# A change to a kernel

A Trainium2 kernel in raw Bass. Each change is traced through the code before it is run; then its result is given, and at the end why.

## The inputs

From the reference program:

~~~python
kernel_name = 'mk_gnn_resnorm_d2_gnn_r8_3cdf98'
~~~

The reference program's inputs, by name, type and shape:

~~~text
x: float32 [12500, 256]
src: int32 [200000]
dst: int32 [200000]
edge_type_64: int32 [200000]
L0_gnn_query_emb: float32 [256]
L0_gnn_Wq: float32 [256, 256]
L0_gnn_bq: float32 [256]
L0_gnn_Wk: float32 [256, 256]
L0_gnn_bk: float32 [256]
L0_gnn_Wv: float32 [256, 256]
L0_gnn_bv: float32 [256]
L0_gnn_rel_w: float32 [64, 64]
L0_gnn_Wo: float32 [256, 256]
L0_gnn_bo: float32 [256]
L0_gnn_gamma: float32 [256]
L0_gnn_beta: float32 [256]
L1_gnn_W1: float32 [256, 256]
L1_gnn_b1: float32 [256]
L1_gnn_W2: float32 [256, 256]
L1_gnn_b2: float32 [256]
L1_gnn_wa1: float32 [256]
L1_gnn_ba1: float32 [1]
L1_gnn_wa2: float32 [256]
L1_gnn_ba2: float32 [1]
~~~

## The kernel

This version passes the check below. Parts that the changes do not touch are left out, as marked.

~~~python
import concourse.bass as bass
from concourse import mybir
from contextlib import ExitStack
fp32 = mybir.dt.float32
bf16 = mybir.dt.bfloat16
i32 = mybir.dt.int32
ALU = mybir.AluOpType
ACT = mybir.ActivationFunctionType
AX = mybir.AxisListType
P = 128
N = 12500
E = 200000
D = 256
H = 4
DH = D // H
R = 64
NB = -(-N // P)
LAST_ROWS = N - (NB - 1) * P
T = -(-E // P)
U = 4
# ... lines 21 to 28 left out
G = -(-(T + NB - 1) // TURN) * V
QUARTER = G // 4
S = G * U
BANKS = -(-S // 512)
C = S // P
AW = D + H
XW = D + 4
LOGN = 18
FREE = 11
F = (1 << LOGN) // P
NODE_BITS = 14
NODE_MASK = (1 << NODE_BITS) - 1
KEY_BIAS = 1 << 30
PAD_NODE = NB * P - 1
EPS = 1e-5
LOWEST = -1.0e30
assert S % P == 0 and C * P >= T and PAD_NODE >= N and PAD_NODE < (1 << NODE_BITS) and NB <= P
def plan_merges():
    plan, turn, now = [], 1, sum(range(1, FREE + 1)) % 2
    for k in range(FREE + 1, LOGN + 1):
        plan.append((turn, now))
        between = k - FREE
        turn += 6 + 4 + (2 * (between - 2) + 4 if between > 1 else 0)
        plan.append((turn - 4, between % 2))
        turn += 4 + 2 * FREE
        now = FREE % 2
    return plan, turn, now
MERGES, MERGED_AT, MERGED_IN = plan_merges()
class Serial:
    def __init__(self, eng, sem, per_loop=0):
        self.eng, self.sem, self.per_loop, self.n, self.turn = eng, sem, per_loop, 0, 0
    def __call__(self, ins):
        self.n += 1
        ins.then_inc(self.sem, 1)
        self.eng.wait_ge(self.sem, self.turn + self.n)
    def enter(self, i, per_turn):
        self.turn, self.start, self.per = i * per_turn, self.n, per_turn
    def leave(self, turns):
        assert self.n - self.start == self.per, (self.n, self.start, self.per)
        self.n, self.turn = self.start + self.per * turns, 0
def block_pairs(eng, body):
    body(0, 0)
    body(1, 1)
    with eng.Fori(1, NB // 2 - 1) as i:
        body(2 * i, 0)
        body(2 * i + 1, 1)
    body(NB - 2, 0)
    body(NB - 1, 1)
def split_exactly(pool, step, numbers, parts, rest):
    step(pool.tensor_copy(parts[0], numbers))
    step(pool.tensor_tensor(rest, numbers, parts[0], ALU.subtract))
    step(pool.tensor_copy(parts[1], rest))
    step(pool.tensor_tensor(rest, rest, parts[1], ALU.subtract))
    step(pool.tensor_copy(parts[2], rest))
def early(b, n=2):
    return isinstance(b, int) and b < n
def skewed(eng, stages, step=None):
    deepest = max(lag for lag, _ in stages)
    first = -(-(deepest + 4) // 4) * 4
    last = first + (NB - 1 - first) // 4 * 4
    def turn(i, w):
        for lag, stage in stages:
            if not isinstance(i, int) or 0 <= i - lag < NB:
# ... lines 92 to 94 left out
    with eng.Fori(first // 4, last // 4) as i:
# ... lines 96 to 101 left out
    for i in range(last, NB + deepest):
        turn(i, i % 4)
def rows_of(b):
    return LAST_ROWS if isinstance(b, int) and b == NB - 1 else P
def blocks_of(nc, eng, places, g):
    at = (g % QUARTER) * U
    return nc.values_load_multi_w_load_instructions(
        places[g // QUARTER * 32:g // QUARTER * 32 + 1, at:at + U], engines=[eng.engine], min_val=0, max_val=NB - 1,
        skip_runtime_bounds_check_because="the merged order of tiles and blocks ends at the last block")[1]
def gnn_kernel(nc, x, src, dst, edge_type, query, wq, bq, wk, bk, wv, bv, rel_w, wo, bo, gamma, beta,
               w1, b1, w2, b2, wa1, ba1, wa2, ba2, out):
    with ExitStack() as ctx:
        def sb(name, shape, dt=fp32):
            return ctx.enter_context(nc.sbuf_tensor(name, shape, dt))
        def dram(name, shape, dt=fp32):
            return nc.dram_tensor(name, shape, dt, kind="Internal").ap()
        t = {"spent": []}
        t["kv_rows"] = dram("kv_rows", (N, 2 * D))
        t["v_edges"] = dram("v_edges", (S * P, D))
        t["x1_rows"] = dram("x1_rows", (N, D))
        t["xj_rows"] = dram("xj_rows", (N, XW))
        t["what_rows"] = dram("what_rows", (2, S, P), bf16)
        t["local0_in"] = dram("local0_in", (P, S))
        t["sorted_keys"] = dram("sorted_keys", (1 << LOGN,), i32)
        t["node_tab"] = sb("node_tab", [P, NB * AW])
        t["ident"] = sb("ident", [P, P])
        t["ident_h"] = sb("ident_h", [P, P], bf16)
        t["iota"] = sb("iota", [P, P])
        t["ones"] = sb("ones", [P, P])
        t["ones_h"] = sb("ones_h", [P, P], bf16)
        t["other0"] = sb("other0", [P, S], i32)
        t["places0"] = sb("places0", [P, S // 4], i32)
        t["score"] = sb("score", [P, S * H])
        t["a1_tab"] = sb("a1_tab", [P, NB])
        t["x"], t["src"], t["dst"], t["edge_type"], t["out"] = x, src, dst, edge_type, out
        with ExitStack() as layer0:
            t["keys"] = [layer0.enter_context(nc.sbuf_tensor(f"keys{u}", [P, F], i32)) for u in range(2)]
            t["two_signs"] = layer0.enter_context(nc.sbuf_tensor("two_signs", [P, 8], fp32))
            t["local0"] = t["keys"][0][:, 0:S].bitcast(fp32)
            project(nc, t, query, wq, bq, wk, bk, wv, bv)
            build_steps(nc, t, 0)
            edge_scores(nc, t, rel_w)
            softmax_numerators(nc, t)
            aggregate(nc, t)
        t["other1"] = sb("other1", [P, S], i32)
        t["local1"] = sb("local1", [P, S])
        t["places1"] = sb("places1", [P, S // 4], i32)
        build_steps(nc, t, 1)
        update_nodes(nc, t, wo, bo, gamma, beta, w1, b1, w2, b2, wa1, ba1, wa2, ba2)
        attend(nc, t)
        finish(nc, t)
def project(nc, t, query, wq, bq, wk, bk, wv, bv):
    x, tab, ident, ones = t["x"], t["node_tab"], t["ident"], t["ones"]
# ... lines 155 to 324 stand in the diff
            return ctx.enter_context(nc.sbuf_tensor(f"{name}_{layer}", shape, dt))
        def sem(name):
            t["spent"].append(ctx.enter_context(nc.semaphore(f"{name}_{layer}")))
            return t["spent"][-1]
        names = (("dst", "src", "edge_type"), ("key",))[layer]
        other, places = t[f"other{layer}"], t[f"places{layer}"]
        local = t["local1"] if layer else sb("local_made", [P, S])
        raw = {n: t["score"][:, k * S:(k + 1) * S].bitcast(i32).rearrange("q (c e) -> q c e", e=P) for k, n in enumerate(names)}
        node = sb("sorted_src", [P, C, P], i32) if layer else raw["dst"]
        arrays = [node, raw["key"]] if layer else [node, raw["src"], raw["edge_type"]]
        last_block = sb("last_block", [P, C], i32)
        partition = sb("partition", [P, 2])
        iota_p = sb("iota_p", [P, P])
        tile_end = sb("tile_end", [P, C, 2])
        block_row = sb("block_row", [P, C, P])
        before = sb("before", [P, C, 2, P], bf16)
        hit = sb("hit", [P, C, 2, P])
        what = None if layer else sb("what", [P, 2, S], bf16)
        turned_what = None if layer else sb("turned_what", [P, 2, C, P], bf16)
        ps_tile = ctx.enter_context(nc.psum_tensor(f"ps_tile_{layer}", [P, BANKS * 4, P], fp32))
        ps_val = [ctx.enter_context(nc.psum_tensor(f"ps_val{k}_{layer}", [P, 4, P], fp32)) for k in range(BANKS)]
        pads_set, edges_in, pool_step, dve_step = sem("tile_pads"), sem("edges_in"), sem("steps_pool_step"), sem("steps_dve_step")
        ids_set, before_ready, tile_ready, far_ready = sem("ids_set"), sem("before_ready"), sem("tile_ready"), sem("far_ready")
        tile_left = sem("tile_left")
        hit_ready, val_ready = sem("hit_ready"), sem("val_ready")
        val_left = [sem(f"val_left{k}") for k in range(BANKS)]
        nodes_set, what_turned, what_copied, stored = sem("nodes_set"), sem("what_turned"), sem("what_copied"), sem("steps_stored")
        ps_what = ps_tile[:, :, :].rearrange("p c s -> p (c s)").bitcast(bf16).rearrange("p (n c e) -> p n c e", n=2, e=P)
        fills = [(v, range(j * 4, min(C, j * 4 + 4))) for j in range(BANKS) for v in range(len(arrays))]
        full_c = T // P
        full_q = E // P - full_c * P
        rest = E - (full_c * P + full_q) * P
        loads = 1 if layer else 3 * 3
        block = ctx.enter_context(nc.Block())
        @block.sync
        def _(sp):
            if layer:
                sp.dma_start(raw["key"][:, :, :], t["sorted_keys"][0:C * P * P].rearrange("(c q e) -> q c e", q=P, e=P))\
                    .then_inc(edges_in, 16)
                sp.wait_ge(edges_in, 16)
                return
            sp.wait_ge(pads_set, 1)
# ... lines 367 to 380 left out
        def _(pool):
            step = Serial(pool, pool_step)
            if layer == 0:
                for n, pad in zip(names, (PAD_NODE, 0, 0)):
                    step(nc.gpsimd.memset(raw[n][:, full_c:C, :], pad))
                pool.sem_inc(pads_set, 1)
            step(nc.gpsimd.iota(iota_p[:, :], [[1, P]], base=P, channel_multiplier=0,
                                allow_small_or_imprecise_dtypes=True))
            step(nc.gpsimd.iota(partition[:, :], [[P, 2]], base=0, channel_multiplier=1,
                                allow_small_or_imprecise_dtypes=True))
            step(nc.gpsimd.memset(tile_end[:, 0, 0:1], -1.0))
            pool.sem_inc(ids_set, 1)
        @block.scalar
        def _(act):
# ... lines 395 to 398 left out
            for n, (v, chunks) in enumerate(fills):
# ... lines 400 to 411 left out
        def _(dve):
            step = Serial(dve, dve_step)
            dve.wait_ge(ids_set, 1)
            dve.wait_ge(edges_in, loads * 16)
            if layer:
                step(dve.tensor_scalar(node[:, :, :], raw["key"][:, :, :], NODE_BITS, NODE_MASK,
                                       ALU.logical_shift_right, ALU.bitwise_and))
            step(dve.tensor_scalar(last_block[:, :], node[:, :, P - 1], 7, None, ALU.logical_shift_right))
            step(dve.tensor_scalar(tile_end[:, :, 1], last_block[:, :], partition[:, 0:1], None, ALU.add))
            step(dve.tensor_scalar(tile_end[:, 1:C, 0], tile_end[:, 0:C - 1, 1], -float(P), None, ALU.add))
# ... lines 422 to 425 left out
            if layer:
                step(dve.tensor_scalar(raw["key"][:, :, :], raw["key"][:, :, :], NODE_MASK, None, ALU.bitwise_and))
# ... lines 428 to 431 left out
            dve.sem_inc(hit_ready, 1)
            step(dve.tensor_tensor(block_row[:, :, :], iota_p[:, :].unsqueeze(1).broadcast_to([P, C, P]), ps_tile[:, 0:C, :],
                                   ALU.subtract))
            dve.sem_inc(tile_left, 1)
# ... lines 436 to 439 left out
            for n, (v, chunks) in enumerate(fills):
                if v == 0:
                    dve.wait_ge(val_ready, n + 1)
                    dve.scalar_tensor_tensor(local[:, chunks[0] * P:(chunks[-1] + 1) * P].rearrange("p (c s) -> p c s", s=P),
                                             block_row[:, chunks[0]:chunks[-1] + 1, :], -float(P),
                                             ps_val[n % BANKS][:, 0:len(chunks), :], ALU.mult, ALU.add).then_inc(val_left[n % BANKS], 1)
            for k in range(BANKS):
                dve.wait_ge(val_left[k], len(range(k, len(fills), BANKS)))
            if layer == 0:
                step(dve.tensor_scalar(what[:, 0, :], local[:, :], -1.0, float(P), ALU.max, ALU.min))
                dve.sem_inc(nodes_set, 1)
        @block.tensor
        def _(pe):
            pe.wait_ge(before_ready, 1)
            for j in range(BANKS):
                chunks = range(j * 4, min(C, j * 4 + 4))
                for k in range(2):
                    last = nc.tensor.matmul(ps_tile[:, chunks[0]:chunks[-1] + 1, :], t["ones_h"][:, :],
# ... lines 458 to 462 left out
            for n, (v, chunks) in enumerate(fills):
# ... lines 464 to 471 left out
            if layer == 0:
                pe.wait_ge(tile_left, 1)
                pe.wait_ge(nodes_set, 1)
                for n in range(2):
                    for c in range(C):
                        last = nc.tensor.transpose(ps_what[:, n, c, :], what[:, n, c * P:(c + 1) * P], t["ident_h"][:, :])
                    last.then_inc(what_turned, 1)
def edge_scores(nc, t, rel_w):
    with ExitStack() as ctx:
        def sb(name, shape, dt=fp32):
            return ctx.enter_context(nc.sbuf_tensor(name, shape, dt))
        def pb(name, shape, dt=fp32):
            return ctx.enter_context(nc.psum_tensor(name, shape, dt))
        def sem(name):
            t["spent"].append(ctx.enter_context(nc.semaphore(name)))
            return t["spent"][-1]
        rel_in = sb("rel_in", [R, DH])
        rel_02 = sb("rel_02", [R, DH])
# ... lines 490 to 493 left out
        ps_q = [pb(f"ps_q{u}", [P, U, D]) for u in range(2)]
        ps_rel = [pb(f"ps_rel{u}", [P, U, DH]) for u in range(2)]
        weights_in, rel_ready = sem("rel_in_sem"), sem("rel_ready")
        rows_in, rows_used = [nc.alloc_semaphore(name=f"s_rows_in{u}") for u in range(KV_RING)], sem("s_rows_used")
# ... lines 498 to 500 left out
        keys, two_signs, ident = t["keys"], t["two_signs"], t["ident"]
        pair = [keys[0][:, :].bitcast(fp32), keys[1][:, :].bitcast(fp32)]
        ps_flip = pb("ps_flip", [P, 2, 512])
# ... lines 504 to 507 left out
        def _(sp):
            sp.dma_start(rel_in[:, :], rel_w).then_inc(weights_in, 16)
            def spread(g):
                if g >= SPREAD:
                    sp.wait_ge(hot_ready, g - SPREAD + 1)
                sp.dma_start(apart[g % SPREAD][:, :, :, :].rearrange("p n k e -> p n (k e)"),
                             t["what_rows"][:, g * U:(g + 1) * U, :].rearrange("n k e -> n (k e)").partition_broadcast(P))\
# ... lines 515 to 517 left out
            for g in range(G):
                if g + SPREAD - 1 < G:
                    spread(g + SPREAD - 1)
                if g == MERGED_AT + 4:
                    sp.wait_ge(merged, 1)
                    sp.dma_start(t["sorted_keys"].rearrange("(p f) -> p f", f=F), keys[MERGED_IN][:, :]).then_inc(keys_out, 16)
# ... lines 524 to 533 left out
        def _(pool):
            nc.gpsimd.iota(minus_p[:, :], [[1, 1]], base=0, channel_multiplier=-1,
                           allow_small_or_imprecise_dtypes=True).then_inc(minus_ready, 1)
            for g in range(G):
# ... lines 538 to 540 left out
                for k in range(U):
                    pool.indirect_dma_start(out=rows[g % KV_RING][:, k, :], out_offset=None, in_=t["kv_rows"],
                                            in_offset=bass.IndirectOffsetOnAxis(ap=t["other0"][:, g * U + k:g * U + k + 1], axis=0))\
                        .then_inc(rows_in[g % KV_RING], 16)
        @block.scalar
        def _(act):
            act.wait_ge(weights_in, 16)
            nc.scalar.mul(rel_02[:, :], rel_in[:, :], 0.2).then_inc(rel_ready, 1)
            act.wait_ge(minus_ready, 1)
            for g in range(G):
                act.wait_ge(spread_in[g % SPREAD], 16 * (g // SPREAD + 1))
                nc.scalar.activation(apart[g % SPREAD][:, :, :, :], apart[g % SPREAD][:, :, :, :], ACT.Abs,
                                     bias=minus_p[:, 0:1]).then_inc(apart_ready, 1)
# ... lines 554 to 556 left out
                nc.scalar.activation(hot[g % 2][:, :, :, :], apart[g % SPREAD][:, :, :, :], ACT.Relu,
                                     scale=-1.0, bias=t["ones"][:, 0:1]).then_inc(hot_ready, 1)
                for f, (at, _) in enumerate(MERGES):
                    q = g - at - 4
                    if 0 <= q < 4:
                        act.wait_ge(flipped, 4 * f + q + 1)
                        nc.scalar.copy(pair[0][:, q * 512:(q + 1) * 512], ps_flip[:, q % 2, :]).then_inc(flip_copied, 1)
        @block.vector
        def _(dve):
            def halves(now, distance, first, end):
                return (z[:, first:end].rearrange("p (n two d) -> p n two d", two=2, d=distance) for z in (pair[now], pair[1 - now]))
            def merge():
                flips, done, now = 0, 0, MERGES[0][1]
                for k in range(FREE + 1, LOGN + 1):
                    for q in range(4):
                        v = pair[now][:, q * F // 4:(q + 1) * F // 4]
                        if done:
                            dve.wait_ge(exchanged, done)
                        dve.tensor_scalar(v, v, two_signs[:, k - FREE - 1:k - FREE], None, ALU.mult).then_inc(to_flip, 1)
                        yield
                    yield
                    yield
                    now = 0
                    for j in range(k - FREE - 1, -1, -1):
                        parts = 4 if j in (0, k - FREE - 1) else 1
                        for q in range(parts):
                            if j == k - FREE - 1:
                                dve.wait_ge(flip_copied, 4 * flips + q + 1)
                            else:
                                dve.wait_ge(exchanged, done)
                            a, b = halves(now, 1 << j, q * F // parts, (q + 1) * F // parts)
                            dve.tensor_tensor(b[:, :, 0, :], a[:, :, 0, :], a[:, :, 1, :], ALU.min)
                            if parts == 1:
                                yield
# ... lines 591 to 593 left out
                            elif q == parts - 1:
                                last.then_inc(exchanged, 1)
                            yield
                        if j:
                            done += 1
                        now = 1 - now
                    flips += 2
                    for _ in range(4):
                        yield
                    dve.wait_ge(flip_copied, 4 * flips)
                    now = 0
                    for j in range(FREE - 1, -1, -1):
                        if j < FREE - 1:
                            dve.wait_ge(exchanged, done)
                        a, b = halves(now, 1 << j, 0, F)
                        dve.tensor_tensor(b[:, :, 0, :], a[:, :, 0, :], a[:, :, 1, :], ALU.min)
                        yield
                        dve.tensor_tensor(b[:, :, 1, :], a[:, :, 0, :], a[:, :, 1, :], ALU.max).then_inc(exchanged, 1)
                        done += 1
                        now = 1 - now
                        yield
                assert now == MERGED_IN
                dve.wait_ge(exchanged, done)
                dve.sem_inc(merged, 1)
                yield
            merging = merge()
            for g in range(G):
# ... lines 621 to 627 left out
                dve.tensor_tensor(key, key, ps_q[g % 2][:, :, :], ALU.mult).then_inc(picked_used, 1)
# ... lines 629 to 658 left out
def softmax_numerators(nc, t):
    with ExitStack() as ctx:
        def sb(name, shape, dt=fp32):
            return ctx.enter_context(nc.sbuf_tensor(name, shape, dt))
        def sem(name):
            return ctx.enter_context(nc.semaphore(name))
        W = S * H
        tab = t["node_tab"]
# ... lines 667 to 689 left out
        dve_step, differs_ready, restart_ready = sem("dve_step4"), sem("differs_ready"), sem("restart_ready")
        block = ctx.enter_context(nc.Block())
        @block.tensor
        def _(pe):
            ident = t["ident"]
# ... lines 695 to 729 left out
        def _(act):
# ... lines 731 to 736 left out
            nc.scalar.activation(by_head(restart[:, 0:W])[:, :, :, 1:P], differs[:, :, 1:P].unsqueeze(2).broadcast_to([P, C, H, P - 1]),
                                 ACT.Copy, scale=LOWEST).then_inc(restart_ready, 1)
# ... lines 739 to 747 left out
        def _(dve):
# ... lines 749 to 756 left out
            dve.tensor_tensor(differs[:, :, 1:P], other[:, :, 1:P], other[:, :, 0:P - 1], ALU.not_equal).then_inc(differs_ready, 1)
# ... lines 758 to 764 left out
            for k, edge, none in ((2, P - 1, 2.0), (3, 0, 1.0)):
                shape = [P, C, H]
# ... lines 767 to 770 left out
            dve.sem_inc(ends_ready, 1)
# ... lines 772 to 788 left out
            dve.sem_inc(carry_ready, 1)
# ... lines 790 to 803 left out
def aggregate(nc, t):
    with ExitStack() as ctx:
        def sb(name, shape, dt=fp32):
            return ctx.enter_context(nc.sbuf_tensor(name, shape, dt))
        def sem(name):
            return ctx.enter_context(nc.semaphore(name))
        tab = t["node_tab"]
# ... lines 811 to 849 left out
        def _(dve):
# ... lines 851 to 856 left out
            def add(g):
                blocks = blocks_of(nc, dve, t["places0"], g)
                dve.wait_ge(summed, g + 1)
                for k in range(U):
# ... lines 861 to 863 left out
                    dve.tensor_tensor(acc, acc, ps_sum[g % 2][:, k, 0:AW], ALU.add).then_inc(added, 1)
            dve.memset(tab[:, 0:S * H], 0.0).then_inc(cleared, 1)
# ... lines 866 to 885 left out
def update_nodes(nc, t, wo, bo, gamma, beta, w1, b1, w2, b2, wa1, ba1, wa2, ba2):
    with ExitStack() as ctx:
        def sb(name, shape, dt=fp32):
            return ctx.enter_context(nc.sbuf_tensor(name, shape, dt))
        def ring(name, shape):
            return [sb(f"{name}{u}", shape) for u in range(4)]
        def pb(name, shape):
            return ctx.enter_context(nc.psum_tensor(name, shape, fp32))
        def sem(name):
            return ctx.enter_context(nc.semaphore(name))
        tab, ident, ones_h = t["node_tab"], t["ident"], t["ones_h"]
# ... lines 897 to 899 left out
        b_row, b_rest = (sb(f"n_b_row{k}", [3 * D // P, P])[:, :] for k in range(2))
        b_part = [sb(f"n_b_part{k}", [3 * D // P, P], bf16)[:, :] for k in range(3)]
        b_parts = sb("b_parts6", [3, 3 * D], bf16)
        x_in, v_in, xj = ring("n_x", [P, D]), ring("n_v", [P, D]), ring("n_xj", [P, XW])
# ... lines 904 to 910 left out
        weights_in, v_loaded, x_loaded = sem("n_weights_in"), [sem(f"n_v_loaded{u}") for u in range(4)], [sem(f"n_x_loaded{u}") for u in range(4)]
# ... lines 912 to 914 left out
        h02_ready, xj_ready, pads_set = sem("h02_ready"), sem("xj_ready"), sem("xj_pads_set")
        x1_stored, xj_stored = [sem(f"x1_stored{u}") for u in range(4)], [sem(f"xj_stored{u}") for u in range(4)]
        dve_step, pool_step = sem("dve_step6"), sem("pool_step6")
        dve_turn, b_parts_in = sem("n_turn"), nc.alloc_semaphore(name="n_b_parts_in")
        block = ctx.enter_context(nc.Block())
        @block.sync
        def _(sp):
            sp.dma_start(w_o[:, :, :], wo.rearrange("(c p) n -> p c n", p=P)).then_inc(weights_in, 16)
            for k, (w, b) in enumerate(((w1, b1), (w2, b2))):
                sp.dma_start(w_12[:, :, k * D:(k + 1) * D], w.rearrange("(c p) n -> p c n", p=P)).then_inc(weights_in, 16)
                sp.dma_start(b_row[2 * k + 2:2 * k + 4, :], b.rearrange("(a n) -> a n", n=P)).then_inc(weights_in, 16)
            sp.dma_start(b_row[0:2, :], bo.rearrange("(a n) -> a n", n=P)).then_inc(weights_in, 16)
            for n, a in (("gamma", gamma), ("beta", beta), ("wa1", wa1), ("wa2", wa2)):
                sp.dma_start(wide[n][:, :], a.partition_broadcast(P)).then_inc(weights_in, 16)
            for k, a in enumerate((ba1, ba2)):
                sp.dma_start(ba[:, k:k + 1], a.partition_broadcast(P)).then_inc(weights_in, 16)
            def load_v(b, s):
# ... lines 932 to 934 left out
                sp.dma_start(v_in[s][0:r, :], t["kv_rows"][bass.ds(b * P, r), D:2 * D]).then_inc(v_loaded[s], 16)
            def load_x(b, s):
# ... lines 937 to 939 left out
                sp.dma_start(x_in[s][0:r, :], t["x"][bass.ds(b * P, r), :]).then_inc(x_loaded[s], 16)
            def store_x1(b, s):
                r = rows_of(b)
                sp.wait_ge(normed[1], b + 1)
                sp.dma_start(t["x1_rows"][bass.ds(b * P, r), :], x1[s][0:r, :]).then_inc(x1_stored[s], 16)
            def store_xj(b, s):
                r = rows_of(b)
                sp.wait_ge(xj_ready, b + 1)
                sp.dma_start(t["xj_rows"][bass.ds(b * P, r), :], xj[s][0:r, :]).then_inc(xj_stored[s], 16)
# ... lines 949 to 954 left out
        def _(pool):
            step = Serial(pool, pool_step, 4 * 2)
            for s in range(4):
                nc.gpsimd.memset(xj[s][:, D:XW], 0.0).then_inc(pads_set, 1)
            nc.gpsimd.memset(eps[:, :], EPS).then_inc(pads_set, 1)
            nc.gpsimd.memset(zero[:, :], 0.0).then_inc(pads_set, 1)
            pool.wait_ge(weights_in, 12 * 16)
            split_exactly(nc.gpsimd, step, b_row, b_part, b_rest)
            for k in range(3):
                pool.dma_start(b_parts[k:k + 1, :], b_part[k]).then_inc(b_parts_in, 16)
            def affine(b, s):
# ... lines 966 to 968 left out
                nc.gpsimd.tensor_tensor(z[s][:, :], z[s][:, :], x_in[s][:, :], ALU.add).then_inc(z_ready, 1)
            skewed(pool, [(4, affine)], step)
        @block.scalar
        def _(act):
            act.wait_ge(pads_set, 6)
            def sqrt(k):
                def f(b, s):
                    act.wait_ge(var_ready[k], b + 1)
                    nc.scalar.activation(small[s][:, 16 + k:17 + k], small[s][:, 9 + 2 * k:10 + 2 * k], ACT.Sqrt, bias=eps[:, 0:1]).then_inc(std_ready[k], 1)
                return f
            def normalise(k):
                def f(b, s):
# ... lines 981 to 986 left out
                    nc.scalar.activation(dst[s][:, :], src[s][:, :], ACT.Identity, scale=small[s][:, 20 + 2 * k:21 + 2 * k],
                                         bias=small[s][:, 21 + 2 * k:22 + 2 * k]).then_inc(normed[k], 1)
# ... lines 989 to 995 left out
            def fifth(b, s):
                act.wait_ge(h_ready, b + 1)
                nc.scalar.activation(h02[s][:, :], ps_h[s % 2][:, :], ACT.Copy, scale=0.2).then_inc(h02_ready, 1)
# ... lines 999 to 1002 left out
        def _(pe):
            pe.wait_ge(weights_in, 12 * 16)
            pe.wait_ge(b_parts_in, 3 * 16)
# ... lines 1006 to 1019 left out
            def project_x1(b, s):
# ... lines 1021 to 1025 left out
                nc.tensor.matmul(ps_h[s % 2][:, :], ones_h[0:3, :], b_parts[:, D:3 * D], start=False, stop=True).then_inc(h_ready, 1)
            def project_msg(b, s):
# ... lines 1028 to 1032 left out
                nc.tensor.matmul(ps_o[s % 2][:, :], ones_h[0:3, :], b_parts[:, 0:D], start=False, stop=True).then_inc(o_ready, 1)
            skewed(pe, [(2, turn_msg), (3, project_msg), (6, turn_x1), (7, project_x1)])
        @block.vector
        def _(dve):
            step = Serial(dve, dve_step, 4 * 10)
            dve.wait_ge(weights_in, 12 * 16)
            dve.wait_ge(pads_set, 6)
            def stats(k):
                def f(b, s):
                    v, m = (y, z)[k][s], small[s]
                    if k == 0:
                        dve.wait_ge(o_ready, b + 1)
                        dve.wait_ge(x_loaded[s], (b - s) * 4 + 16 if not isinstance(b, int) else 16 * (b // 4 + 1))
# ... lines 1046 to 1049 left out
                    dve.sem_inc(dve_turn, 1)
                    dve.bn_aggr(m[:, 8 + 2 * k:10 + 2 * k], m[:, 24:30]).then_inc(var_ready[k], 1)
                return f
            def scale(k):
                def f(b, s):
# ... lines 1055 to 1057 left out
                    dve.scalar_tensor_tensor(m[:, 21 + 2 * k:22 + 2 * k], m[:, 8 + 2 * k:9 + 2 * k], -1.0, m[:, 20 + 2 * k:21 + 2 * k],
                                             ALU.mult, ALU.mult).then_inc(scale_ready[k], 1)
                return f
            def message(b, s):
                m, acc = small[s], tab[:, bass.ds(b * AW, D)]
                den = tab[:, bass.ds(b * AW + D, H)]
                dve.wait_ge(v_loaded[s], (b - s) * 4 + 16 if not isinstance(b, int) else 16 * (b // 4 + 1))
# ... lines 1065 to 1069 left out
                dve.scalar_tensor_tensor(msg[s][:, :], v_in[s][:, :], m[:, 0:1], msg[s][:, :], ALU.mult, ALU.add).then_inc(msg_ready, 1)
            def scores(b, s):
                dve.wait_ge(h02_ready, b + 1)
                if not early(b, 4):
                    dve.wait_ge(xj_stored[s], (b - s) * 4 if not isinstance(b, int) else 16 * (b // 4))
# ... lines 1075 to 1079 left out
                dve.tensor_tensor(xj[s][:, D:D + 1], small[s][:, 33:34], ba[:, 1:2], ALU.add).then_inc(xj_ready, 1)
            skewed(dve, [(4, stats(0)), (1, message), (4, scale(0)), (5, stats(1)), (8, scores), (5, scale(1))], step)
            dve.wait_ge(xj_ready, NB)
def attend(nc, t):
    with ExitStack() as ctx:
        def sb(name, shape, dt=fp32):
            return ctx.enter_context(nc.sbuf_tensor(name, shape, dt))
        def sem(name):
            return ctx.enter_context(nc.semaphore(name))
        tab = t["node_tab"]
# ... lines 1090 to 1131 left out
        def _(dve):
# ... lines 1133 to 1138 left out
            def add_logits(g):
                dve.wait_ge(rows_in[g % RING], 16 * U * (g // RING + 1))
                dve.wait_ge(a1_ready, g + 1)
                dve.tensor_tensor(logit[g % 2][:, :], ps_a1[g % 2][:, :], rows[g % RING][:, :, D], ALU.add).then_inc(logit_ready, 1)
            def add(g):
                blocks = blocks_of(nc, dve, t["places1"], g)
                dve.wait_ge(summed, g + 1)
                for k in range(U):
# ... lines 1147 to 1149 left out
                    dve.tensor_tensor(acc, acc, ps_sum[g % 2][:, k, :], ALU.add).then_inc(added, 1)
# ... lines 1151 to 1168 left out
                    last = nc.tensor.transpose(ps_hot[:, k, :], hot[g % 4][:, k, :], t["ident"][:, :])
# ... lines 1170 to 1192 left out
def finish(nc, t):
    with ExitStack() as ctx:
        def ring(name, shape):
            return [ctx.enter_context(nc.sbuf_tensor(f"{name}{u}", shape, fp32)) for u in range(4)]
        def sem(name):
            return ctx.enter_context(nc.semaphore(name))
        tab = t["node_tab"]
# ... lines 1200 to 1202 left out
        var_ready, std_ready, scale_ready, normed, dve_step = sem("f_var"), sem("f_std"), sem("f_scale"), sem("f_normed"), sem("f_dve_step")
# ... lines 1204 to 1206 left out
        def _(sp):
            def load(b, s):
                if not early(b, 4):
                    sp.wait_ge(var_ready, b - 3)
                r = rows_of(b)
                sp.dma_start(x1[s][0:r, :], t["x1_rows"][bass.ds(b * P, r), :]).then_inc(loaded[s], 16)
            def store(b, s):
                r = rows_of(b)
                sp.wait_ge(normed, b + 1)
                sp.dma_start(t["out"][bass.ds(b * P, r), :], y[s][0:r, :]).then_inc(stored[s], 16)
            skewed(sp, [(0, load), (4, store)])
            for s in range(4):
                sp.wait_ge(stored[s], 16 * len(range(s, NB, 4)))
        @block.scalar
        def _(act):
            act.wait_ge(eps_set, 1)
            def sqrt(b, s):
                act.wait_ge(var_ready, b + 1)
                nc.scalar.activation(small[s][:, 8:9], small[s][:, 7:8], ACT.Sqrt, bias=eps[:, 0:1]).then_inc(std_ready, 1)
            def normalise(b, s):
                act.wait_ge(scale_ready, b + 1)
                nc.scalar.activation(y[s][:, :], y[s][:, :], ACT.Identity, scale=small[s][:, 9:10], bias=small[s][:, 10:11]).then_inc(normed, 1)
            skewed(act, [(3, normalise), (2, sqrt)])
        @block.vector
        def _(dve):
            dve.memset(eps[:, :], EPS).then_inc(eps_set, 1)
            step = Serial(dve, dve_step, 4 * 3)
            def stats(b, s):
                m = small[s]
                dve.wait_ge(loaded[s], (b - s) * 4 + 16 if not isinstance(b, int) else 16 * (b // 4 + 1))
                if not early(b, 4):
                    dve.wait_ge(stored[s], (b - s) * 4 if not isinstance(b, int) else 16 * (b // 4))
                step(dve.scalar_tensor_tensor(y[s][:, :], x1[s][:, :], 2.0, tab[:, bass.ds(b * AW, D)], ALU.mult, ALU.add))
                step(dve.bn_stats(m[:, 0:6], y[s][:, :]))
                dve.sem_inc(dve_turn, 1)
                dve.bn_aggr(m[:, 6:8], m[:, 0:6]).then_inc(var_ready, 1)
            def scale(b, s):
# ... lines 1244 to 1246 left out
                dve.scalar_tensor_tensor(m[:, 10:11], m[:, 6:7], -1.0, m[:, 9:10], ALU.mult, ALU.mult).then_inc(scale_ready, 1)
# ... lines 1248 to 1265 left out
~~~

## The check

Each version is built for the chip and then run in the instruction-level simulator with its race detector on. The run must end, and the outputs must be finite and agree with the reference within bounds. A version can fail by a data race, a semaphore race, a deadlock, NaN or inf, wrong values, a read of memory that it has not written, or a refusal by the build. The simulator fills memory that was never written with NaN and refuses most reads of bytes that still belong to an earlier tile.

## Change 1, to the kernel above

~~~diff
--- before.py
+++ after.py
@@ -155,170 +155,183 @@
     with ExitStack() as ctx:
         def sb(name, shape, dt=fp32):
             return ctx.enter_context(nc.sbuf_tensor(name, shape, dt))
+        def pb(name, shape):
+            return [ctx.enter_context(nc.psum_tensor(f"{name}{u}", shape, fp32)) for u in range(2)]
         def sem(name):
             t["spent"].append(ctx.enter_context(nc.semaphore(name)))
             return t["spent"][-1]
-        x_in = [sb(f"x_in{u}", [P, D]) for u in range(2)]
+        x_in = [sb(f"x_in{u}", [P, D]) for u in range(4)]
         enh = [sb(f"enh{u}", [P, 2, P]) for u in range(2)]
-        kv_out = [sb(f"kv_out{u}", [P, 2 * D]) for u in range(2)]
+        kv_out = [sb(f"kv_out{u}", [P, 2 * D]) for u in range(4)]
         w_qkv = sb("w_qkv", [P, 2, 3 * D])
-        b_qkv, b_rest = sb("b_qkv", [3 * D // P, P]), sb("b_rest", [3 * D // P, P])
-        b_part = [sb(f"b_part{k}", [3 * D // P, P], bf16) for k in range(3)]
-        b_parts = sb("b_parts", [3, 3 * D], bf16)
-        q_col = sb("q_col", [P, 2])
-        q01 = sb("q01", [P, 2])
+        b_wide = sb("b_wide", [P, 3 * D])
+        q_col, q01 = sb("q_col", [P, 2]), sb("q01", [P, 2])
         keys, two_signs = t["keys"], t["two_signs"]
-        sign = sb("sign", [P, 8])
-        pbit = sb("pbit", [P, 8], i32)
-        pid = sb("pid", [P, 1], i32)
-        ps_xt = ctx.enter_context(nc.psum_tensor("ps_xt", [P, 2, P], fp32))
-        ps_q = ctx.enter_context(nc.psum_tensor("ps_q", [P, D], fp32))
-        ps_kv = [ctx.enter_context(nc.psum_tensor(f"ps_kv{u}", [P, 2 * D], fp32)) for u in range(2)]
-        consts_set, weights_in, x_loaded = sem("consts_set"), sem("weights_in"), [sem("x_loaded0"), sem("x_loaded1")]
-        xt_ready, enh_ready, mm_done = sem("xt_ready"), sem("enh_ready"), sem("mm_done")
-        evacuated = sem("evacuated")
-        kv_stored, q01_ready = [nc.alloc_semaphore(name=f"kv_stored{u}") for u in range(2)], sem("q01_ready")
-        pool_step, dve_step = sem("pool_step"), sem("dve_step")
-        keys_in, pads_set = sem("keys_in"), sem("pads_set")
-        b_parts_in, q_left = nc.alloc_semaphore(name="b_parts_in"), sem("q_left")
+        sign, pbit, pid = sb("sign", [P, 8]), sb("pbit", [P, 8], i32), sb("pid", [P, 1], i32)
+        ps_xt, ps_q, ps_kv = pb("ps_xt", [P, 2, P]), pb("ps_node_q", [P, D]), pb("ps_node_kv", [P, 2 * D])
+        consts_set, weights_in, biases_in = sem("consts_set"), sem("weights_in"), sem("biases_in")
+        x_loaded, kv_stored = [sem(f"x_loaded{u}") for u in range(4)], [sem(f"kv_stored{u}") for u in range(4)]
+        xt_ready, enh_ready, kv_done, q_done = sem("xt_ready"), sem("enh_ready"), sem("kv_done"), sem("q_done")
+        kv_ready, q_kept, q01_ready, bias_ready = sem("kv_ready"), sem("q_kept"), sem("q01_ready"), sem("bias_ready")
+        pool_step, keys_in, pads_set, key_step = sem("pool_step"), sem("keys_in"), sem("pads_set"), sem("key_step")
         full_p = E // F
+        even_p = full_p // 32 * 32
         rest = E - full_p * F
         block = ctx.enter_context(nc.Block())
         @block.sync
         def _(sp):
+            def load(b):
+                r = rows_of(b)
+                sp.dma_start(x_in[b % 4][0:r, :], x[b * P:b * P + r, :]).then_inc(x_loaded[b % 4], 16)
+            load(0)
+            with nc.allow_non_contiguous_dma(reason="256 numbers, once"):
+                sp.dma_start(q_col[:, :], query.rearrange("(c p) -> p c", p=P)).then_inc(weights_in, 16)
+            for n, w in ((1, wk), (2, wv), (0, wq)):
+                sp.dma_start(w_qkv[:, :, n * D:(n + 1) * D], w.rearrange("(c p) n -> p c n", p=P)).then_inc(weights_in, 16)
+            for b in range(1, 4):
+                load(b)
+            for n, a in enumerate((bq, bk, bv)):
+                sp.dma_start(b_wide[:, n * D:(n + 1) * D], a.partition_broadcast(P)).then_inc(biases_in, 16)
             sp.wait_ge(pads_set, 1)
             for n, a in enumerate((t["src"], t["dst"])):
-                sp.dma_start(keys[n][0:full_p, :], a[0:full_p * F].rearrange("(p f) -> p f", f=F)).then_inc(keys_in, 16)
+                sp.dma_start(keys[n][0:even_p, :], a[0:even_p * F].rearrange("(p f) -> p f", f=F)).then_inc(keys_in, 16)
+                sp.dma_start(keys[n][even_p:full_p, :], a[even_p * F:full_p * F].rearrange("(p f) -> p f", f=F)).then_inc(keys_in, 16)
                 sp.dma_start(keys[n][full_p:full_p + 1, 0:rest],
                              a[full_p * F:E].rearrange("(p f) -> p f", p=1)).then_inc(keys_in, 16)
-            for n, (w, b) in enumerate(((wq, bq), (wk, bk), (wv, bv))):
-                sp.dma_start(w_qkv[:, :, n * D:(n + 1) * D], w.rearrange("(c p) n -> p c n", p=P)).then_inc(weights_in, 16)
-                sp.dma_start(b_qkv[2 * n:2 * n + 2, :], b.rearrange("(a n) -> a n", n=P)).then_inc(weights_in, 16)
-            with nc.allow_non_contiguous_dma(reason="256 numbers, once"):
-                sp.dma_start(q_col[:, :], query.rearrange("(c p) -> p c", p=P)).then_inc(weights_in, 16)
-            def load(b, u):
+            for b in range(NB):
+                if b + 4 < NB:
+                    sp.wait_ge(xt_ready, b + 1)
+                    load(b + 4)
                 r = rows_of(b)
-                sp.dma_start(x_in[u][0:r, :], x[bass.ds(b * P, r), :]).then_inc(x_loaded[u], 16)
-            load(0, 0)
-            load(1, 1)
-            def body(b, u):
-                sp.wait_ge(xt_ready, b + 1)
-                if not (isinstance(b, int) and b + 2 >= NB):
-                    load(b + 2, u)
-            with sp.Fori(0, NB // 2 - 2) as i:
-                body(2 * i, 0)
-                body(2 * i + 1, 1)
-            body(NB - 4, 0)
-            body(NB - 3, 1)
+                sp.wait_ge(kv_ready, b + 1)
+                sp.dma_start(t["kv_rows"][b * P:b * P + r, :], kv_out[b % 4][0:r, :]).then_inc(kv_stored[b % 4], 16)
+            for u in range(4):
+                sp.wait_ge(kv_stored[u], 16 * len(range(u, NB, 4)))
         @block.gpsimd
         def _(pool):
             step = Serial(pool, pool_step)
+            for m, base in ((t["ident"], 0.0), (t["ident_h"], 0.0)):
+                step(nc.gpsimd.memset(m[:, :], base))
+                step(nc.gpsimd.affine_select(out=m[:, :], in_=m[:, :], compare_op=ALU.not_equal, fill=1.0,
+                                             base=0, pattern=[[-1, P]], channel_multiplier=1))
+            pool.sem_inc(consts_set, 1)
             step(nc.gpsimd.memset(keys[0][96:P, :], PAD_NODE))
             nc.gpsimd.memset(keys[1][96:P, :], 0).then_inc(pads_set, 1)
             pool.wait_ge(pads_set, 1)
-            for m, base in ((t["ident"], 0.0), (t["ident_h"], 0.0), (ones, 1.0)):
-                step(nc.gpsimd.memset(m[:, :], base))
-            for m in (t["ident"], t["ident_h"]):
-                step(nc.gpsimd.affine_select(out=m[:, :], in_=m[:, :], compare_op=ALU.not_equal, fill=1.0,
-                                             base=0, pattern=[[-1, P]], channel_multiplier=1))
+            step(nc.gpsimd.memset(ones[:, :], 1.0))
             step(nc.gpsimd.iota(t["iota"][:, :], [[1, P]], base=0, channel_multiplier=0,
                                 allow_small_or_imprecise_dtypes=True))
             step(nc.gpsimd.iota(pid[:, :], [[1, 1]], base=0, channel_multiplier=1))
             step(nc.gpsimd.memset(t["a1_tab"][:, :], 0.0))
             step(nc.gpsimd.memset(t["ones_h"][:, :], 1.0))
             pool.sem_inc(consts_set, 1)
-            pool.wait_ge(weights_in, 7 * 16)
-            split_exactly(nc.gpsimd, step, b_qkv[:, :], [p[:, :] for p in b_part], b_rest[:, :])
-            for k in range(3):
-                pool.dma_start(b_parts[k:k + 1, :], b_part[k][:, :]).then_inc(b_parts_in, 16)
-            def body(b, u):
-                r = rows_of(b)
-                pool.wait_ge(evacuated, b + 1)
-                pool.dma_start(t["kv_rows"][bass.ds(b * P, r), :], kv_out[u][0:r, :]).then_inc(kv_stored[u], 16)
-            block_pairs(pool, body)
-            for u in range(2):
-                pool.wait_ge(kv_stored[u], NB // 2 * 16)
         @block.scalar
         def _(act):
-            act.wait_ge(weights_in, 7 * 16)
+            act.wait_ge(weights_in, 4 * 16)
             nc.scalar.mul(q01[:, :], q_col[:, :], 0.1).then_inc(q01_ready, 1)
             act.wait_ge(q01_ready, 1)
-            def enhance(b, u):
+            for b in range(NB):
                 act.wait_ge(xt_ready, b + 1)
+                if b >= 2:
+                    act.wait_ge(q_done, b - 1)
                 for c in range(2):
-                    last = nc.scalar.activation(enh[u][:, c, :], ps_xt[:, c, :], ACT.Identity, bias=q01[:, c:c + 1])
+                    last = nc.scalar.activation(enh[b % 2][:, c, :], ps_xt[b % 2][:, c, :], ACT.Identity, bias=q01[:, c:c + 1])
                 last.then_inc(enh_ready, 1)
-            def evacuate(b, u):
-                act.wait_ge(mm_done, b + 1)
-                if not early(b):
-                    act.wait_ge(kv_stored[u], (b - u) * 8)
-                nc.scalar.activation(tab[:, bass.ds(b * AW, D)], ps_q[:, :], ACT.Copy, scale=float(DH) ** -0.5)\
-                    .then_inc(q_left, 1)
-                nc.scalar.activation(kv_out[u][:, :], ps_kv[u][:, :], ACT.Copy).then_inc(evacuated, 1)
-            enhance(0, 0)
-            def body(b, u):
-                if not (isinstance(b, int) and b == NB - 1):
-                    enhance(b + 1, 1 - u)
-                evacuate(b, u)
-            block_pairs(act, body)
+                if b == 0:
+                    act.wait_ge(biases_in, 3 * 16)
+                    nc.scalar.mul(b_wide[:, 0:D], b_wide[:, 0:D], float(DH) ** -0.5).then_inc(bias_ready, 1)
         @block.tensor
         def _(pe):
+            def transpose(b):
+                pe.wait_ge(x_loaded[b % 4], 16 * (b // 4 + 1))
+                if b >= 2:
+                    pe.wait_ge(enh_ready, b - 1)
+                for c in range(2):
+                    last = nc.tensor.transpose(ps_xt[b % 2][:, c, :], x_in[b % 4][:, c * P:(c + 1) * P], ident[:, :])
+                last.then_inc(xt_ready, 1)
             pe.wait_ge(consts_set, 1)
-            pe.wait_ge(weights_in, 7 * 16)
-            pe.wait_ge(b_parts_in, 3 * 16)
-            def transpose(b, u):
-                pe.wait_ge(x_loaded[u], (b - u) * 8 + 16)
+            transpose(0)
+            pe.wait_ge(weights_in, 4 * 16)
+            for b in range(NB):
+                if b + 1 < NB:
+                    transpose(b + 1)
+                pe.wait_ge(enh_ready, b + 1)
+                if b >= 2:
+                    pe.wait_ge(kv_ready, b - 1)
                 for c in range(2):
-                    last = nc.tensor.transpose(ps_xt[:, c, :], x_in[u][:, c * P:(c + 1) * P], ident[:, :])
-                last.then_inc(xt_ready, 1)
-            def body(b, u):
-                pe.wait_ge(enh_ready, b + 1)
-                if not (isinstance(b, int) and b == NB - 1):
-                    transpose(b + 1, 1 - u)
-                if not early(b):
-                    pe.wait_ge(evacuated, b - 1)
-                for o, (lo, hi) in ((ps_kv[u][:, :], (D, 3 * D)), (ps_q[:, :], (0, D))):
-                    if lo == 0 and not early(b, 1):
-                        pe.wait_ge(q_left, b)
-                    for c in range(2):
-                        nc.tensor.matmul(o, enh[u][:, c, :], w_qkv[:, c, lo:hi], start=(c == 0), stop=False)
-                    last = nc.tensor.matmul(o, t["ones_h"][0:3, :], b_parts[:, lo:hi], start=False, stop=True)
-                last.then_inc(mm_done, 1)
-            transpose(0, 0)
-            block_pairs(pe, body)
+                    last = nc.tensor.matmul(ps_kv[b % 2][:, :], enh[b % 2][:, c, :], w_qkv[:, c, D:3 * D], start=(c == 0), stop=(c == 1))
+                last.then_inc(kv_done, 1)
+                if b >= 2:
+                    pe.wait_ge(q_kept, b - 1)
+                for c in range(2):
+                    last = nc.tensor.matmul(ps_q[b % 2][:, :], enh[b % 2][:, c, :], w_qkv[:, c, 0:D], start=(c == 0), stop=(c == 1))
+                last.then_inc(q_done, 1)
         @block.vector
         def _(dve):
-            step = Serial(dve, dve_step)
             pair = [keys[0][:, :].bitcast(fp32), keys[1][:, :].bitcast(fp32)]
-            dve.wait_ge(keys_in, 64)
-            dve.wait_ge(consts_set, 1)
-            step(dve.tensor_scalar(keys[0][:, :], keys[0][:, :], NODE_BITS, KEY_BIAS,
-                                   ALU.logical_shift_left, ALU.bitwise_or))
-            step(dve.tensor_tensor(keys[0][:, :], keys[0][:, :], keys[1][:, :], ALU.bitwise_or))
-            for m in range(7):
-                step(dve.tensor_scalar(pbit[:, m:m + 1], pid[:, :], m, 1, ALU.logical_shift_right, ALU.bitwise_and))
-            step(dve.tensor_scalar(sign[:, 0:7], pbit[:, 0:7], -2.0, 1.0, ALU.mult, ALU.add))
-            step(dve.memset(sign[:, 7:8], 1.0))
-            step(dve.tensor_tensor(two_signs[:, 0:7], sign[:, 0:7], sign[:, 1:8], ALU.mult))
-            now = 0
-            for k in range(1, FREE + 1):
-                z = pair[now]
-                if k == 1:
-                    v = z.rearrange("p (n s w) -> p n s w", s=2, w=2)[:, :, 1, :]
-                    step(dve.tensor_scalar(v, v, -1.0, None, ALU.mult))
-                elif k < FREE:
-                    v = z.rearrange("p (n s w) -> p n s w", s=4, w=1 << (k - 1))[:, :, 1:3, :]
-                    step(dve.tensor_scalar(v, v, -1.0, None, ALU.mult))
-                else:
-                    v = z[:, F // 2:F]
-                    step(dve.tensor_scalar(v, v, -1.0, None, ALU.mult))
-                    step(dve.tensor_scalar(z, z, sign[:, 0:1], None, ALU.mult))
-                for j in range(k - 1, -1, -1):
-                    a, b = (x.rearrange("p (n two d) -> p n two d", two=2, d=1 << j) for x in (pair[now], pair[1 - now]))
-                    dve.tensor_tensor(b[:, :, 0, :], a[:, :, 0, :], a[:, :, 1, :], ALU.min)
-                    step(dve.tensor_tensor(b[:, :, 1, :], a[:, :, 0, :], a[:, :, 1, :], ALU.max))
-                    now = 1 - now
-            assert now == MERGES[0][1]
+            def sort():
+                step = Serial(dve, key_step)
+                dve.wait_ge(keys_in, 6 * 16)
+                dve.wait_ge(consts_set, 2)
+                dve.tensor_scalar(keys[0][:, :], keys[0][:, :], NODE_BITS, KEY_BIAS, ALU.logical_shift_left, ALU.bitwise_or).then_inc(key_step, 1)
+                yield
+                dve.wait_ge(key_step, 1)
+                dve.tensor_tensor(keys[0][:, :], keys[0][:, :], keys[1][:, :], ALU.bitwise_or).then_inc(key_step, 1)
+                yield
+                step.n = 2
+                for m in range(7):
+                    step(dve.tensor_scalar(pbit[:, m:m + 1], pid[:, :], m, 1, ALU.logical_shift_right, ALU.bitwise_and))
+                step(dve.tensor_scalar(sign[:, 0:7], pbit[:, 0:7], -2.0, 1.0, ALU.mult, ALU.add))
+                step(dve.memset(sign[:, 7:8], 1.0))
+                step(dve.tensor_tensor(two_signs[:, 0:7], sign[:, 0:7], sign[:, 1:8], ALU.mult))
+                yield
+                done, now = step.n, 0
+                for k in range(1, FREE + 1):
+                    z = pair[now]
+                    if k == 1:
+                        v = z.rearrange("p (n s w) -> p n s w", s=2, w=2)[:, :, 1, :]
+                    elif k < FREE:
+                        v = z.rearrange("p (n s w) -> p n s w", s=4, w=1 << (k - 1))[:, :, 1:3, :]
+                    else:
+                        v = z[:, F // 2:F]
+                    dve.wait_ge(key_step, done)
+                    dve.tensor_scalar(v, v, -1.0, None, ALU.mult).then_inc(key_step, 1)
+                    done += 1
+                    yield
+                    if k == FREE:
+                        dve.wait_ge(key_step, done)
+                        dve.tensor_scalar(z, z, sign[:, 0:1], None, ALU.mult).then_inc(key_step, 1)
+                        done += 1
+                        yield
+                    for j in range(k - 1, -1, -1):
+                        a, b = (v.rearrange("p (n two d) -> p n two d", two=2, d=1 << j) for v in (pair[now], pair[1 - now]))
+                        dve.wait_ge(key_step, done)
+                        dve.tensor_tensor(b[:, :, 0, :], a[:, :, 0, :], a[:, :, 1, :], ALU.min)
+                        yield
+                        dve.tensor_tensor(b[:, :, 1, :], a[:, :, 0, :], a[:, :, 1, :], ALU.max).then_inc(key_step, 1)
+                        done += 1
+                        now = 1 - now
+                        yield
+                assert now == MERGES[0][1]
+                dve.wait_ge(key_step, done)
+            sorting = sort()
+            dve.wait_ge(biases_in, 3 * 16)
+            dve.wait_ge(bias_ready, 1)
+            for b in range(NB):
+                dve.wait_ge(kv_done, b + 1)
+                if b >= 4:
+                    dve.wait_ge(kv_stored[b % 4], 16 * (b // 4))
+                dve.tensor_tensor(kv_out[b % 4][:, :], ps_kv[b % 2][:, :], b_wide[:, D:3 * D], ALU.add).then_inc(kv_ready, 1)
+                if b >= 6:
+                    next(sorting, None)
+                dve.wait_ge(q_done, b + 1)
+                dve.scalar_tensor_tensor(tab[:, b * AW:b * AW + D], ps_q[b % 2][:, :], float(DH) ** -0.5, b_wide[:, 0:D],
+                                         ALU.mult, ALU.add).then_inc(q_kept, 1)
+                if b >= 6 and b % 3:
+                    next(sorting, None)
+            for _ in sorting:
+                pass
+            dve.wait_ge(q_kept, NB)
 def build_steps(nc, t, layer):
     with ExitStack() as ctx:
         def sb(name, shape, dt=fp32):
~~~

### Trace

1. Inventory of the diff, in order.
   - `x_in` and `kv_out` grow from 2 to 4 slots. `b_wide` replaces the split bias buffers.
   - `ps_xt` and `ps_q` each become a pair, as `ps_kv` already was.
   - Semaphores: `biases_in`, `kv_done`, `q_done`, `kv_ready`, `q_kept`, `bias_ready` and `key_step` are new. `mm_done`, `evacuated`, `q_left`, `b_parts_in` and `dve_step` go. `kv_stored` now comes from `sem`.
   - SP: new load order, keys in three pieces each, and the `kv_rows` stores move here from Pool.
   - Pool: identities first, `consts_set` raised twice, bias split and stores removed.
   - ACT: enhances only, plus one scaling of bq.
   - PE: unrolled, with no bias matmul.
   - DVE: evacuates both PSUM results and interleaves the key sort through a generator.

2. Sizes: NB = 98, LAST_ROWS = 84, F = 2048, `full_p` = 97, `even_p` = 96, `rest` = 1344. Key pieces are rows 0:96, 96:97 and 97:98 with 1344 columns. They are disjoint and cover 98304*2 + 2048 + 1344 = 200000 numbers. Three pieces for two arrays make 6 transfers, and `dve.wait_ge(keys_in, 6 * 16)` matches.

3. Could the pad memsets over 96:P collide with the key loads? `step(...)` waits for the `keys[0]` memset to complete before the `keys[1]` memset issues. That one raises `pads_set`, and SP waits for 1. Both are complete by then.

4. Start-up counts. `weights_in` gets q_col and three matrices, 4 in all; ACT and PE wait for 64. `biases_in` gets 3, and both waiters ask for 48. `consts_set` reaches 1 after four serialised steps on `ident` and `ident_h`, which covers PE's transpose. It reaches 2 after `pid` exists, and the sort waits for 2. Pool waits on no other engine, so SP's `pads_set` wait resolves.

5. `x_in` ring. Loads 0 to 3 go out without waiting. Trip b=0 waits `xt_ready` 1, then loads block 4 into slot 0. Trip 93 waits 94, then loads 97 into slot 1, 84 rows. PE waits `16 * (b // 4 + 1)`: 16 for block 0, 32 for block 4, 400 for block 97. Only one load per slot semaphore is in flight, because the next follows a transpose that waited for the preceding count. Rows 84:128 of block 97 hold block 93's finite data, so NaN is not read.

6. PE against ACT on `ps_xt` and `enh`. `transpose(2)` waits `enh_ready` 1, meaning ACT has read slot 0. ACT at b=2 waits `q_done` 1. PE issues KV before Q on block 0, and the Trainium skill's TensorE page states that matmuls complete in program order, so both uses of `enh[0]` are finished. At b=97 these waits become 96, the count for block 95. The slot is free.

7. PE against DVE. KV of b=2 waits `kv_ready` 1 and Q waits `q_kept` 1, each posted by the DVE instruction that reads the slot. DVE waits `kv_done` b+1 and `q_done` b+1. The last trip asks for 98 and PE posts 98. Each group has two matmuls with start on c=0 and stop on c=1, and no other group is open between them.

8. Can two slots of `ps_xt` or `ps_q`, each 1 KiB, share a bank? ACT reads `ps_xt[0]` while PE writes `ps_xt[1]`, so a shared bank would collide by the Trainium skill's PSUM page.
   - In the old code `ps_xt` and `ps_q` were also 1 KiB neighbours. Q matmul b waited only for `q_left` b, posted before ACT's `enhance(b + 1)`. So PE wrote `ps_q` unordered with ACT's read of `ps_xt`, and that version passes.
   - Packed halves would have been caught there. One bank per tensor gives 6 of 8 banks now. The pairs are then separate.

9. `kv_out` ring. DVE at b=4 waits `kv_stored[0]` 16; at b=97 it waits `kv_stored[1]` 384, from stores 1 to 93, 24 of them. SP stores after `kv_ready` b+1. The final waits are 25, 25, 24 and 24 times 16, matching slots 0 to 3. The kv_rows bytes have landed before the phase closes.

10. Is there a cycle? SP at trip b needs `xt_ready` b+1 and `kv_ready` b+1. PE at trip b transposes b+1, whose load was issued on SP trip b-3. DVE at b needs store b-4, already issued. At b=6 DVE enters the sort and waits for keys, issued before SP's loop. ACT's `biases_in` wait at b=0 depends on loads with no prior compute. DVE's `bias_ready` wait depends on that and on ACT's earlier waits for `weights_in` and `xt_ready` 1, which PE's `transpose(0)` posts. Everything advances.

11. Bias arithmetic. ACT scales bq by 1/8 in place after `biases_in` and posts `bias_ready`; DVE waits for it before its loop. Q becomes ps*0.125 + bq*0.125, equal to the former scaled sum. Columns D:3D hold bk and bv, matching the wk, wv columns. Each DVE instruction has one PSUM input and one SBUF input, which the PSUM page allows.

12. Sort counts. Two opening operations make `key_step` 2, and `step.n = 2` follows. Ten steps (7+1+1+1) bring it to 12, and `done` starts at 12. For k=1: the negation waits 12 and posts 13; min waits 13; max posts 14. The next stage waits 14.
    - Does min, which posts nothing, reach the next reader? Max follows on the same strict-FIFO DVE queue, as the old pair did, and the PSUM or SBUF work interleaved between them touches neither key buffer. Max's completion therefore covers min.
    - At k=11 the half negation is waited for before the whole multiply by `sign`. The total ends at 12 + 12 + 66 = 90.
    - Generator locals `a`, `b`, `v` do not alter the outer `b`, because `sort` is its own function.

13. Does the sort finish? It yields 3 + 12 + 132 = 147 times; the loop offers 92 + 61 = 153 calls, and `for _ in sorting` drains any rest. The last wait covers the sorted keys, and `now` has the parity of 66, as before.

14. Space. Project's buffers grow by about 6 KiB to roughly 23 KiB. With S = 1664 suggested by the sizes, persistent tensors and keys take near 152 KiB, far from 208 KiB. Semaphores number 23 here. Later phases' allocations and the clearing of `spent` are partly left out; `kv_stored` is now SP-driven, like `x_loaded`, which already used `sem`.

15. Weighing: no count disagrees and no buffer is reused early. The riskiest new access is PE writing one `ps_xt` or `ps_q` slot while ACT or DVE reads the other; `pe.wait_ge(enh_ready, b - 1)` and `pe.wait_ge(q_kept, b - 1)` guard slot reuse, with separate banks by step 8. The forecast is a pass, with residual risk in unseen names and clearing.

Verdict before the run: it passes the check (chance of passing: 88 in 100).

### Result

The version passed the check. It also gave the right result on a Trainium2 chip.

## Why change 1 passed

A near version failed with a data race:

~~~text
RaceCondition: Serialization hazard (Pool instruction with Q7 core 0 writing SBUF partitions 96-111 then Pool instruction with Q7 core 6 writing SBUF partitions 96-111): the earlier instruction is Pool instruction #11 and engine Pool is only synchronized with Pool instructions through #10 when the current instruction issues; two Q7 cores both reading, or both writing, the same 16 SBUF partitions at the same time can corrupt data and hang the Pool engine (seen on trn2 hardware). Make the Pool engine wait for the earlier instruction's completion before it issues the current one.
Earlier instruction:
[cut]
~~~

From that version to this one:

~~~diff
--- before.py
+++ after.py
@@ -218,4 +218,5 @@
             step(nc.gpsimd.memset(keys[0][96:P, :], PAD_NODE))
             nc.gpsimd.memset(keys[1][96:P, :], 0).then_inc(pads_set, 1)
+            pool.wait_ge(pads_set, 1)
             step(nc.gpsimd.memset(ones[:, :], 1.0))
             step(nc.gpsimd.iota(t["iota"][:, :], [[1, P]], base=0, channel_multiplier=0,
~~~

The near version lacks only `pool.wait_ge(pads_set, 1)` after the `keys[1]` pad memset. `nc.gpsimd.memset(keys[1][96:P, :], 0)` is not wrapped in `step`; it raises only `pads_set`. Its operand starts at partition 96, so Q7 core 0 writes partitions 96-111. The next Pool instruction, `step(nc.gpsimd.memset(ones[:, :], 1.0))`, starts at partition 0, so core 6 writes the same 16 partitions. `step` waits after its own instruction, not before it, and thus does not hold the `ones` memset back.

The message names core 0 then core 6 on 96-111, with Pool synchronised only through #10 when #11 is the earlier instruction. It prints no tensor names, but of the Pool instructions in the changed phase only this memset starts at partition 96 with no completion wait after it, and that wait is the only line by which the passing version differs. The `keys[0]` memset is excluded by its own `step`.

The deciding rule comes from the message: two Q7 cores both writing the same 16 partitions need a completion wait between the instructions, even for different tensors. The Trainium skill's GPSIMD page supports the premise that consecutive Pool instructions are no barrier between cores.

In the kernel before the change, the same wait stood ahead of the `ident` memset. Change 1 moves the identities forward, which makes `ones` the follower, and keeps the wait between. The given version also ran correctly on a chip; no chip run of the near version is shown.

The trace in hindsight. No step decided it fully. Step 3 read the right lines and quoted the `pads_set` order, but asked only whether "the pad memsets over 96:P" collide with the key loads. The Pool neighbour, the `ones` memset, was not examined, so the risk shown by the near version was left open; step 15 named a PSUM access as riskiest instead.

Step 12's count of 90, step 13's 147 yields against 153 calls, and step 14's 23 semaphores all recount correctly.

Step 14 guessed S = 1664 and left later allocation and the clearing of `spent` open. Step 8 inferred one bank per tensor from the old kernel passing. Step 12 took the max's completion to cover the min from queue order. The pass and the right result on the chip show that none of these doubts became a fault in this version; the guessed size itself stays unconfirmed.

To carry over. When Pool instructions are reordered around one whose operand starts at a nonzero partition, check that a completion wait or an explicit drain stands between it and the next Pool instruction whose operand has a different start partition and covers the same 16 partitions, where both read or both write them, even when the tensors differ.
